# A change to a kernel

A Trainium2 kernel in raw Bass. Each change is traced through the code before it is run; then its result is given, and at the end why.

## The inputs

From the reference program:

~~~python
kernel_name = 'mk_prb_d1_jaxref_r4_b561d4'
_drawn_inputs = setup_inputs
def setup_inputs(seed: int=0):
    np.random.seed(seed)
    _w = jnp.asarray
    def _L0_attn_setup():
        import jax, jax.numpy as jnp
        import numpy as np
        D_MODEL = 512
        NUM_HEADS = 16
        DK = D_MODEL // NUM_HEADS
        key = jax.random.key(seed)
        kx, kq, kk, kv, ko = jax.random.split(key, 5)
        s = 1.0 / np.sqrt(D_MODEL)
        return {'x': jax.random.normal(kx, (4, 512, D_MODEL), dtype=jnp.float32), 'Wq': jax.random.normal(kq, (D_MODEL, D_MODEL), dtype=jnp.float32) * s, 'Wk': jax.random.normal(kk, (D_MODEL, D_MODEL), dtype=jnp.float32) * s, 'Wv': jax.random.normal(kv, (D_MODEL, D_MODEL), dtype=jnp.float32) * s, 'Wo': jax.random.normal(ko, (D_MODEL, D_MODEL), dtype=jnp.float32) * s}
    _L0_attn_in = _L0_attn_setup()
    def _L0_ffn_setup():
        import jax, jax.numpy as jnp
        import numpy as np
        B, S, H, I = (1, 64, 512, 1536)
        def _quantized_matmul(x, w, scale):
            wq = w.astype(jnp.float8_e4m3fn).astype(x.dtype)
            y = jnp.einsum('bsi,io->bso', x, wq)
            return y * scale
        key = jax.random.key(seed)
        ks = jax.random.split(key, 7)
        return {'x': jax.random.normal(ks[0], (B, S, H), dtype=jnp.float32), 'gate_w': jax.random.normal(ks[1], (H, I), dtype=jnp.float32) * 0.02, 'up_w': jax.random.normal(ks[2], (H, I), dtype=jnp.float32) * 0.02, 'down_w': jax.random.normal(ks[3], (I, H), dtype=jnp.float32) * 0.02, 'gate_scale': jax.random.uniform(ks[4], (I,), dtype=jnp.float32, minval=0.5, maxval=1.5), 'up_scale': jax.random.uniform(ks[5], (I,), dtype=jnp.float32, minval=0.5, maxval=1.5), 'down_scale': jax.random.uniform(ks[6], (H,), dtype=jnp.float32, minval=0.5, maxval=1.5)}
    _L0_ffn_in = _L0_ffn_setup()
    _d = {'L0_attn_x': _L0_attn_in['x'], 'L0_attn_Wq': _L0_attn_in['Wq'], 'L0_attn_Wk': _L0_attn_in['Wk'], 'L0_attn_Wv': _L0_attn_in['Wv'], 'L0_attn_Wo': _L0_attn_in['Wo'], 'L0_ffn_gate_w': _L0_ffn_in['gate_w'], 'L0_ffn_up_w': _L0_ffn_in['up_w'], 'L0_ffn_down_w': _L0_ffn_in['down_w'], 'L0_ffn_gate_scale': _L0_ffn_in['gate_scale'], 'L0_ffn_up_scale': _L0_ffn_in['up_scale'], 'L0_ffn_down_scale': _L0_ffn_in['down_scale']}
    _x0 = _d['L0_attn_x']
    _d['L0_attn_x'] = jax.random.normal(jax.random.fold_in(jax.random.key(seed), 1), (4, 1024, 512), dtype=_x0.dtype)
    del _x0
    return _d
def setup_inputs(seed=0):
    import zlib
    import numpy as np
    out = dict(_drawn_inputs(seed))
    spreads = {}
    factors = {}
    for name, (base, spread) in spreads.items():
        noise = np.random.default_rng([zlib.crc32(name.encode()), seed]).standard_normal(out[name].shape)
        drawn = base * np.exp(spread * noise) if base else spread * noise
        out[name] = jnp.asarray(drawn.astype(out[name].dtype))
    for name, factor in factors.items():
        out[name] = (out[name] * factor).astype(out[name].dtype)
    return out
~~~

## The kernel

This version passes the check below. Parts that the changes do not touch are left out, as marked.

~~~python
from contextlib import ExitStack
import concourse.bass as bass
from concourse import mybir
F32 = mybir.dt.float32
F16 = mybir.dt.float16
I32 = mybir.dt.int32
U32 = mybir.dt.uint32
ALU = mybir.AluOpType
ACT = mybir.ActivationFunctionType
AX = mybir.AxisListType
RMAX = bass.bass_isa.ReduceOp.max
ds = bass.ds
P = 128
B, S, D = 4, 1024, 512
H, DK = 16, 32
INNER = 1536
KC = D // P
FC = INNER // P
NH = B * H
TILE = 512
NT = B * S // TILE
NB = TILE // P
QB = S // P
VE = 2 * DK + 2
VN = 2 * DK + 1
HI, LO = 0, 1
TERMS = ((HI, HI), (HI, LO), (LO, HI))
EPS = 1e-5
NEWTON = 3
GUESS = float(0x5F3759DF)
EXP_BITS = 0x7F800000
MSCALE = 1024.0
MASKED = -3.0e38
HEADS_PER_IT = 4
NIT = NH // HEADS_PER_IT
LAG = S // (2 * P)
FT = 2 * P
M_UNITS = ([(i, 0, (i + 1) * P, i) for i in range(4)]
           + [u for i in range(4, 8) for u in ((i, 0, 512, i), (i, 512, (i + 1) * P - 512, i + 4))])
E_UNITS = [[(0, 0, 512)], [(1, 128, 384), (3, 384, 128)], [(2, 256, 256), (6, 768, 256)],
           [(0, 512, 512)], [(1, 512, 512)], [(2, 512, 512)], [(3, 512, 512)],
           [(4, 512, 512)], [(5, 640, 384), (7, 896, 128)]]
NM, NE = len(M_UNITS), len(E_UNITS)
DIAGONAL = {0: 0, 1: 384, 2: 256, 7: 0, 8: 384}
ND = len(DIAGONAL)
def p_column(j, i):
    for u, pieces in enumerate(E_UNITS):
        at = u * 512
        for key, q0, w in pieces:
            if key == j and q0 <= i * P < q0 + w:
                return at + i * P - q0
            at += w
POOL_LOW = (3, 4, 5, 6)
DVE_LOW = tuple(u for u in range(NE) if u not in POOL_LOW)
RING = 6
STEPS = HEADS_PER_IT * NE
def low_parts(units, k):
    return len(units) * (k // NE) + sum(u <= k % NE for u in units)
PV_STEP = {1: (0, 1), 2: (2,), 3: (3,), 5: (4,), 6: (5,), 7: (6,), 8: (7,)}
FFN_STEP = {k: f for f, k in enumerate((0, 2, 5, 7, 9, 12, 14, 16, 19, 21, 23, 26))}
SPLIT_STEP = {9: 0, 15: 1}
TURN_STEP = {11: 0, 16: 1}
PROJ_STEP = {13: 0, 18: 1}
DOWN_STEP = {30: (0, 0), 31: (0, 1), 33: (1, 0), 34: (1, 1)}
def wait(eng, sem, value):
    if isinstance(value, int) and value <= 0:
        return
    eng.wait_ge(sem, value)
def wait_apart(eng, sem, value, counted):
    eng.wait_ge(sem, value)
    if not isinstance(value, int):
        eng.sem_inc(counted, 1)
def prepare(nc, x, weights, ffn, scales, q_dram, k_dram, v_dram, xn_dram, keep, bank):
    wo_t, wg8, wu8, wd8, ident, s_exp, c_out, half_gs, c_ff, ds_row = (
        keep[n] for n in ("wo_t", "wg8", "wu8", "wd8", "ident", "s_exp", "c_out", "half_gs", "c_ff", "ds_row"))
    gate_w, up_w, down_w = ffn
    x_v = x.rearrange("b (u k p) d -> (b u) p k d", k=NB, p=P)
    GC = INNER // 2
    DCOL = D // NT
# ... lines 80 to 82 left out
    with ExitStack() as ctx:
        def sb(name, shape, dt):
            return ctx.enter_context(nc.sbuf_tensor(name, shape, dt))
        def sem(name):
            return ctx.enter_context(nc.semaphore(name))
# ... lines 88 to 149 left out
        LINKS = 4 + 4 * NEWTON
        ROUND_LINKS = 3
        def over_tiles(eng, tile):
            tile(0)
            with eng.Fori(1, NT - 1) as t:
                tile(t)
            tile(NT - 1)
        def has_next(t):
            return not (isinstance(t, int) and t == NT - 1)
        @block.sync
        def _(sp):
            def load_ffn_weights(t):
                for i, src in enumerate((gate_v, up_v)):
                    sp.dma_start(raw[:, i:i + 1, :],
                                 src[ds(t // 2, 1), ds(t % 2, 1)].rearrange("k h p f -> p (k h) f")
                                 ).then_inc(ffw_loaded, 16)
                sp.dma_start(raw[:, 2, :].rearrange("p (c o) -> p c o", c=FC),
                             down_v[ds(t, 1)].rearrange("a p c o -> p (a c) o")).then_inc(ffw_loaded, 16)
# ... lines 168 to 213 left out
            def x_low(t):
                pool.wait_ge(xhi_done, t + 1)
                wait(pool, xt_mm, 4 * t)
                nc.gpsimd.tensor_tensor(x_part[:, LO, :, :], xn[:, :, :], x_part[:, HI, :, :],
                                        ALU.subtract).then_inc(xlo_done, 1)
# ... lines 219 to 226 left out
        def pair_of_pieces(n):
            return bank[(0, 1, 6, 7)[n]][:, :].bitcast(F16).rearrange("p (k o) -> p k o", k=2)
        @block.scalar
        def _(act):
            def x_high(t):
                act.wait_ge(xn_done, t + 1)
                wait(act, xt_mm, 4 * t)
                nc.scalar.copy(x_part[:, HI, :, :], xn[:, :, :]).then_inc(xhi_done, 1)
            def copy_weights(m):
                for n in (0, 2):
                    act.wait_ge(wt_mm, 4 * m + n + 1)
                    nc.scalar.copy(w_t[m][:, n // 2, 0:2, :], pair_of_pieces(n)).then_inc(wt_act, 1)
# ... lines 239 to 268 left out
                def link(ins):
                    done[0] = done[0] + 1
                    ins.then_inc(ln_link, 1)
                    dve.wait_ge(ln_link, done[0])
# ... lines 273 to 295 left out
            def copy_weights(m):
                for n in (1, 3):
                    dve.wait_ge(wt_mm, 4 * m + n + 1)
                    nc.vector.tensor_copy(w_t[m][:, n // 2, 2:4, :], pair_of_pieces(n)).then_inc(wt_dve, 1)
            def step(ins, n):
                ins.then_inc(fin_link, 1)
                dve.wait_ge(fin_link, n)
# ... lines 303 to 387 left out
            def fill(n, part, signal):
                dst = pair_of_pieces(n)
                for k in range(2):
                    for i in range(4):
                        kc = 2 * (n % 2) + k
                        mm = nc.tensor.transpose(dst[:, k, i * P:(i + 1) * P],
                                                 part[:, n // 2, i, kc * P:(kc + 1) * P], ident[:, :])
                mm.then_inc(signal, 1)
# ... lines 396 to 426 left out
def attend(nc, x, out, q_dram, k_dram, v_dram, xn_dram, keep, bank):
    wo_t, wg8, wu8, wd8, ident, s_exp, c_out, half_gs, c_ff, ds_row = (
        keep[n] for n in ("wo_t", "wg8", "wu8", "wd8", "ident", "s_exp", "c_out", "half_gs", "c_ff", "ds_row"))
    x_v = x.rearrange("b (i p) d -> (b i) p d", p=P)
    out_v = out.rearrange("b (i p) d -> (b i) p d", p=P)
    with ExitStack() as ctx:
        def sb(name, shape, dt):
            return ctx.enter_context(nc.sbuf_tensor(name, shape, dt))
        def sem(name):
            return ctx.enter_context(nc.semaphore(name))
# ... lines 437 to 443 left out
        mx = sb("mx", [P, 12], F32)
        m_part = sb("m_part", [P, 16], F16)
        m_row = [sb(f"m_row{i}", [16, P], F16) for i in range(2)]
# ... lines 447 to 451 left out
        a_t = sb("a_t", [P, 2, KC, P], F16)
        xt = sb("xt", [P, 2, KC, FT], F16)
        th = [sb(f"th{i}", [P, FT], F32) for i in range(2)]
        ga = sb("ga", [P, FT], F32)
        fu = [sb(f"fu{i}", [P, FT], F32) for i in range(2)]
        fuse = sb("fuse", [P, 2, FC, FT], F16)
        x_blk = sb("x_blk", [P, 2, D], F32)
        ff_out = sb("ff_out", [P, D], F32)
        res = sb("res", [P, QB, D], F32)
        o_sb = [sb(f"o_sb{i}", [P, D], F32) for i in range(2)]
        st_bank, m_bank = bank[0:2], bank[2:4]
        o_bank, ff_bank, misc = bank[4], bank[5:7], bank[7]
        o_half = o_bank[:, 0:QB // 2 * VN].rearrange("p (i e) -> p i e", e=VN)
        q_loaded = [sem(f"q_loaded{i}") for i in range(4)]
# ... lines 466 to 468 left out
        xb_loaded = sem("xb_loaded")
# ... lines 470 to 472 left out
        mask_set = sem("mask_set")
        m_mm = sem("m_mm")
        m_red = sem("m_red")
        m_link = sem("m_link")
        mt_mm = sem("mt_mm")
        mt_copied = sem("mt_copied")
# ... lines 479 to 483 left out
        p_lo_pool = sem("p_lo_pool")
# ... lines 485 to 495 left out
        res_done = sem("res_done")
# ... lines 497 to 499 left out
        turned = sem("turned")
        op_mm = sem("op_mm")
        o_ready = sem("o_ready")
        dve_waits = sem("dve_waits")
        pool_waits = sem("pool_waits")
        block = ctx.enter_context(nc.Block())
        def over_iterations(eng, step):
            step(0, False)
            with eng.Fori(1, LAG) as it:
                step(it, False)
            with eng.Fori(LAG, NIT) as it:
                step(it, True)
        def load_head(sp, n, i):
            for dst, dram, rows in ((q_st[i], q_dram, (HI, LO, HI)), (k_st[i], k_dram, (HI, HI, LO))):
                for r, w in enumerate(rows):
                    sp.dma_start(dst[r * DK:(r + 1) * DK, :], dram[w, ds(n, 1)].rearrange("a d t -> (a d) t")
                                 ).then_inc(q_loaded[i], 16)
        def load_v(sp, n, i):
            sp.dma_start(v_sb[i][:, :, :], v_dram[ds(n, 1)].rearrange("a p k e -> p (a k) e")
                         ).then_inc(v_loaded[i], 16)
        def take_low(eng, ops, units, it, k, signal):
            if k % NE not in units or (isinstance(it, int) and it == 0 and k < 0):
                return
            s, u = k // NE, k % NE
            at = slice(u * 512, (u + 1) * 512)
            eng.wait_ge(p_hi, STEPS * it + k + 1)
            ops.tensor_tensor(probs[s % 2][:, LO, at], p32[k % RING][:, :], probs[s % 2][:, HI, at],
                              ALU.subtract).then_inc(signal, 1)
        @block.sync
        def _(sp):
            def load_tile(t):
                sp.dma_start(xt[:, :, :, :].rearrange("p w k t -> p (w k) t"),
                             xn_dram[ds(t, 1)].rearrange("a p w k t -> p (a w k) t")).then_inc(xt_loaded, 16)
            def store_row(i, m):
                sp.wait_ge(mt_copied, m)
                sp.dma_start(q_st[i][3 * DK:3 * DK + 2, :], m_row[i % 2][:, :]).then_inc(row_loaded[i], 16)
# ... lines 536 to 541 left out
            def iteration(it, with_out):
                for s in range(HEADS_PER_IT):
                    n = 4 * it + s
                    wait(sp, e_mm, NE * n)
                    load_head(sp, (n + 3) % NH, (s + 3) % 4)
                    wait(sp, pv_mm, 2 * (n - 1))
                    load_v(sp, (n + 2) % NH, (s + 2) % 4)
                    if s == 2:
                        wait(sp, res_done, 2 * it)
                        sp.dma_start(x_blk[:, :, :], x_v[ds(2 * it, 2)].rearrange("a p d -> p a d")
                                     ).then_inc(xb_loaded, 16)
                        if with_out:
                            for i in range(2):
                                store_out(2 * (it - LAG) + i, i, it - LAG)
                    if s == 3:
                        sp.wait_ge(ff_mm, FC * (it + 1))
                        load_tile((it + 1) % NIT)
                    store_row((s + 1) % 4, n + 2)
            def store_out(b, i, r):
                sp.wait_ge(o_ready, 2 * r + i + 1)
                sp.dma_start(out_v[ds(b, 1)].rearrange("a p d -> p (a d)"), o_sb[i][:, :]).then_inc(out_stored[i], 16)
# ... lines 563 to 574 left out
        def _(pool):
# ... lines 576 to 580 left out
            def low_of_fuse(g, f, it):
                pool.wait_ge(fuse_hi, g + 1)
                nc.gpsimd.tensor_tensor(fuse[:, LO, f, :], fu[f % 2][:, :], fuse[:, HI, f, :],
                                        ALU.subtract).then_inc(fuse_lo, 1)
            def iteration(it, with_out):
                for s in range(HEADS_PER_IT):
                    for u in range(NE):
                        if u in DIAGONAL:
                            wait_apart(pool, exp_done, NE * (4 * it + s) + u + 1, pool_waits)
                            blocks = 2 if DIAGONAL[u] else 1
                            step = DIAGONAL[u] or P
                            at = p32[(s * NE + u) % RING][:, :].rearrange("p (b q) -> p b q", q=P)
                            at = at[:, 0:(blocks - 1) * (step // P) + 1:step // P, :]
                            nc.gpsimd.affine_select(out=at, in_=at, compare_op=ALU.is_ge, fill=0.0, base=0,
                                                    pattern=[[0, blocks], [1, P]], channel_multiplier=-1
                                                    ).then_inc(diag_done, 1)
                        take_low(pool, nc.gpsimd, POOL_LOW, it, s * NE + u - 2, p_lo_pool)
                        if s * NE + u - 1 in FFN_STEP:
                            f = FFN_STEP[s * NE + u - 1]
                            low_of_fuse(FC * it + f, f, it)
            over_iterations(pool, iteration)
            for k in (STEPS - 2, STEPS - 1):
                take_low(pool, nc.gpsimd, POOL_LOW, NIT - 1, k, p_lo_pool)
        @block.scalar
        def _(act):
            def take_high(it, k):
                if isinstance(it, int) and it == 0 and k < 0:
                    return
                s, u = k // NE, k % NE
                act.wait_ge(exp_done, STEPS * it + k + 1)
                if u in DIAGONAL:
                    act.wait_ge(diag_done, ND * (HEADS_PER_IT * it + s) + sorted(DIAGONAL).index(u) + 1)
                if u == 0:
                    wait(act, pv_mm, 2 * (HEADS_PER_IT * it + s - 1))
                nc.scalar.copy(probs[s % 2][:, HI, u * 512:(u + 1) * 512], p32[k % RING][:, :]).then_inc(p_hi, 1)
            def iteration(it, with_out):
                for s in range(HEADS_PER_IT):
                    n = HEADS_PER_IT * it + s
                    for u in range(NE):
                        k = s * NE + u
                        e = NE * n + u
                        act.wait_ge(e_mm, e + 1)
                        old = k - RING
                        if old % NE in POOL_LOW:
                            wait(act, p_lo_pool, HEADS_PER_IT * len(POOL_LOW) * it + low_parts(POOL_LOW, old))
                        else:
                            wait(act, p_lo_dve, HEADS_PER_IT * len(DVE_LOW) * it + low_parts(DVE_LOW, old))
                        nc.scalar.activation(p32[k % RING][:, :], st_bank[(s + u) % 2][:, :],
                                             ACT.Exp, scale=s_exp[:, :]).then_inc(exp_done, 1)
                        take_high(it, k - 1)
                        if k in FFN_STEP:
                            f = FFN_STEP[k]
                            g = FC * it + f
                            act.wait_ge(ff_mm, g + 1)
                            wait(act, ga_done, g - 1)
                            nc.scalar.activation(th[f % 2][:, :], ff_bank[f % 2][:, 0:FT], ACT.Tanh,
                                                 scale=half_gs[:, f:f + 1]).then_inc(tanh_done, 1)
                        if k - 1 in FFN_STEP:
                            f = FFN_STEP[k - 1]
                            g = FC * it + f
                            act.wait_ge(fu_done, g + 1)
                            if f == 0:
                                wait(act, down_mm, 2 * it)
                            nc.scalar.copy(fuse[:, HI, f, :], fu[f % 2][:, :]).then_inc(fuse_hi, 1)
# ... lines 645 to 647 left out
        def _(dve):
            def row_maxima(m, units):
                for u in units:
                    i, k0, w, col = M_UNITS[u]
                    if k0 + w == (i + 1) * P:
                        wait_apart(dve, m_mm, NM * m + u + 1, dve_waits)
                    else:
                        dve.wait_ge(m_mm, NM * m + u + 1)
                    src = m_bank[u % 2][:, 0:w]
                    if k0 + w == (i + 1) * P:
                        ins = nc.vector.tensor_tensor_reduce(
                            out=junk[u % 2][:, 0:w], in0=src, in1=mask[:, 512 - w:512], scale=1.0, scalar=MASKED,
                            op0=ALU.add, op1=ALU.max, accum_out=mx[:, col:col + 1])
                    else:
                        ins = nc.vector.tensor_reduce(mx[:, col:col + 1], src, AX.X, ALU.max)
                    ins.then_inc(m_red, 1)
            def split_maxima(m):
                dve.wait_ge(m_red, NM * (m + 1))
                nc.vector.tensor_tensor(mx[:, 4:8], mx[:, 4:8], mx[:, 8:12], ALU.max).then_inc(m_link, 1)
                dve.wait_ge(m_link, 3 * m + 1)
                wait(dve, mt_mm, m)
                nc.vector.tensor_scalar(m_part[:, 0:8], mx[:, 0:8], -1.0 / MSCALE, None, ALU.mult
                                        ).then_inc(m_link, 1)
                dve.wait_ge(m_link, 3 * m + 2)
                nc.vector.scalar_tensor_tensor(m_part[:, 8:16], mx[:, 0:8], -1.0 / MSCALE, m_part[:, 0:8],
                                               ALU.mult, ALU.subtract).then_inc(m_link, 1)
            def copy_row(m, i, last_use):
                dve.wait_ge(mt_mm, m + 1)
                wait(dve, row_loaded[(i + 2) % 4], 16 * last_use)
                nc.vector.tensor_copy(m_row[i % 2][:, :], m_bank[0][0:16, 0:P // 2].bitcast(F16)
                                      ).then_inc(mt_copied, 1)
            def normalise(n, half):
                batch, head = n // H, n % H
                dve.wait_ge(pv_mm, 2 * n + half + 1)
                nc.vector.tensor_copy(o_low[:, :, :], o_half[:, :, 0:DK])
                nc.vector.reciprocal(rsum[:, :], o_half[:, :, 2 * DK]).then_inc(o_link, 1)
                dve.wait_ge(o_link, 4 * n + 2 * half + 1)
                nc.vector.tensor_tensor(o_sum[:, :, :], o_half[:, :, DK:2 * DK], o_low[:, :, :],
                                        ALU.add).then_inc(o_link, 1)
                dve.wait_ge(o_link, 4 * n + 2 * half + 2)
                blocks = slice(half * QB // 2, (half + 1) * QB // 2)
                dst = attn[:, ds(batch % 2, 1), blocks, ds(head * DK, DK)].rearrange("p a i d -> p (a i) d")
                nc.vector.tensor_tensor(dst, o_sum[:, :, :],
                                        rsum[:, :].unsqueeze(2).broadcast_to([P, QB // 2, DK]),
                                        ALU.mult).then_inc(o_done, 1)
            def split_attention(i, r):
                par, blk = (r // 4) % 2, (r % 4) * 2 + i
                src = attn[:, ds(par, 1), ds(blk, 1), :].rearrange("p a i d -> p (a i d)")
                wait(dve, turn_mm, 2 * r + i)
                nc.vector.tensor_copy(a_part[:, HI, :], src).then_inc(split_link, 1)
                dve.wait_ge(split_link, 2 * r + i + 1)
                nc.vector.tensor_tensor(a_part[:, LO, :], src, a_part[:, HI, :], ALU.subtract
                                        ).then_inc(split_done, 1)
            def copy_turned(i, r):
                dve.wait_ge(turn_mm, 2 * r + i + 1)
                nc.vector.tensor_copy(a_t[:, :, :, :].rearrange("p w k t -> p (w k t)"),
                                      misc[:, :].bitcast(F16)).then_inc(turned, 1)
            def add_output(i, r):
                dve.wait_ge(op_mm, 2 * r + i + 1)
                wait(dve, out_stored[i], 16 * r)
                blk = (r % 4) * 2 + i
                nc.vector.scalar_tensor_tensor(
                    o_sb[i][:, :], misc[:, :], c_out[:, 0:1],
                    res[:, ds(blk, 1), :].rearrange("p a d -> p (a d)"), ALU.mult, ALU.add).then_inc(o_ready, 1)
            def add_down(i, it):
                blk = (it % 4) * 2 + i
                dve.wait_ge(down_mm, 2 * it + i + 1)
                nc.vector.tensor_tensor(ff_out[:, :], misc[:, :], ds_row[:, :], ALU.mult).then_inc(dn_link, 1)
                dve.wait_ge(dn_link, 2 * it + i + 1)
                dve.wait_ge(xb_loaded, 16 * (it + 1))
                nc.vector.tensor_tensor(res[:, ds(blk, 1), :].rearrange("p a d -> p (a d)"), ff_out[:, :],
                                        x_blk[:, i, :], ALU.add).then_inc(res_done, 1)
            for i in range(4):
                last = nc.vector.memset(k_st[i][3 * DK:3 * DK + 2, :], MSCALE)
            last.then_inc(ones_set, 1)
            dve.wait_ge(mask_set, 1)
            row_maxima(0, range(NM))
            split_maxima(0)
            copy_row(0, 0, 0)
            def iteration(it, with_out):
                for s in range(HEADS_PER_IT):
                    n = 4 * it + s
                    for u in range(NE):
                        k = s * NE + u
                        if u < NM // 2:
                            row_maxima(n + 1, (2 * u, 2 * u + 1))
                        if u == NM // 2 - 1:
                            split_maxima(n + 1)
                        if u == NM // 2:
                            copy_row(n + 1, (s + 1) % 4, it if s == 0 else it + 1)
                        if k in FFN_STEP:
                            f = FFN_STEP[k]
                            g = FC * it + f
                            dve.wait_ge(tanh_done, g + 1)
                            wait(dve, fu_done, g)
                            nc.vector.scalar_tensor_tensor(ga[:, :], th[f % 2][:, :], 1.0, ff_bank[f % 2][:, 0:FT],
                                                           ALU.add, ALU.mult).then_inc(ga_done, 1)
                            dve.wait_ge(ga_done, g + 1)
                            wait(dve, fuse_lo, g - 1)
                            nc.vector.scalar_tensor_tensor(fu[f % 2][:, :], ff_bank[f % 2][:, FT:2 * FT],
                                                           c_ff[:, f:f + 1], ga[:, :], ALU.mult, ALU.mult
                                                           ).then_inc(fu_done, 1)
                        take_low(dve, nc.vector, DVE_LOW, it, k - 2, p_lo_dve)
                        if u in (3, NE - 1) and not (isinstance(it, int) and n == 0):
                            normalise(n - 1, int(u == NE - 1))
                        if with_out:
                            if k in SPLIT_STEP:
                                split_attention(SPLIT_STEP[k], it - LAG)
                            if k in TURN_STEP:
                                copy_turned(TURN_STEP[k], it - LAG)
                            if k in PROJ_STEP:
                                add_output(PROJ_STEP[k], it - LAG)
                        if k in DOWN_STEP and DOWN_STEP[k][1] == 1:
                            add_down(DOWN_STEP[k][0], it)
            over_iterations(dve, iteration)
            for k in (STEPS - 2, STEPS - 1):
                take_low(dve, nc.vector, DVE_LOW, NIT - 1, k, p_lo_dve)
            for half in range(2):
                normalise(NH - 1, half)
            dve.wait_ge(o_done, 2 * NH)
            with dve.Fori(NIT, NIT + LAG) as it:
                for i in range(2):
                    split_attention(i, it - LAG)
                    copy_turned(i, it - LAG)
                    add_output(i, it - LAG)
        @block.tensor
        def _(pe):
            def maxima_scores(m, i, units):
                rows = slice(0, 3 * DK)
                for u in units:
                    blk, k0, w, _ = M_UNITS[u]
                    wait(pe, m_red, NM * m + u - 1)
                    if u == 0:
                        wait(pe, mt_copied, m)
                    nc.tensor.matmul(m_bank[u % 2][:, 0:w], q_st[i][rows, blk * P:(blk + 1) * P],
                                     k_st[i][rows, k0:k0 + w], start=True, stop=True).then_inc(m_mm, 1)
            def turn_maxima(m):
                pe.wait_ge(m_link, 3 * (m + 1))
                nc.tensor.transpose(m_bank[0][0:16, 0:P // 2].bitcast(F16), m_part[:, :], ident[:, :]
                                    ).then_inc(mt_mm, 1)
            def scores(n, s, u):
                e = NE * n + u
                wait(pe, exp_done, e - 1)
                at = 0
                for j, q0, w in E_UNITS[u]:
                    mm = nc.tensor.matmul(st_bank[(s + u) % 2][:, at:at + w], k_st[s][:, j * P:(j + 1) * P],
                                          q_st[s][:, q0:q0 + w], start=True, stop=True)
                    at += w
                mm.then_inc(e_mm, 1)
            def values(n, s, i):
                if i % (QB // 2) == 0:
                    wait(pe, o_done, 2 * n + i // (QB // 2))
                for j in range(i + 1):
                    at = p_column(j, i)
                    for part in (HI, LO):
                        mm = nc.tensor.matmul(o_half[:, i % (QB // 2), :], probs[s % 2][:, part, at:at + P],
                                              v_sb[s][:, j, 0:VN], start=(j == 0 and part == HI),
                                              stop=(j == i and part == LO))
                if i % (QB // 2) == QB // 2 - 1:
                    mm.then_inc(pv_mm, 1)
            def start_values(n, s, uses, units):
                if units < NE:
                    pe.wait_ge(v_loaded[s], 16 * uses)
                pe.wait_ge(p_lo_dve, len(DVE_LOW) * n + low_parts(DVE_LOW, units - 1))
                if units == NE:
                    pe.wait_ge(p_lo_pool, len(POOL_LOW) * (n + 1))
            def feed_forward(g, f, it):
                if f == 0:
                    pe.wait_ge(xt_loaded, 16 * (it + 1))
                wait(pe, fu_done, g - 1)
                for h, w8 in enumerate((wg8, wu8)):
                    for part in (HI, LO):
                        for kc in range(KC):
                            mm = nc.tensor.matmul(ff_bank[f % 2][:, h * FT:(h + 1) * FT],
                                                  w8[:, kc, f * P:(f + 1) * P], xt[:, part, kc, :],
                                                  start=(part == HI and kc == 0), stop=(part == LO and kc == KC - 1))
                mm.then_inc(ff_mm, 1)
            def down(i, half, it, with_out):
                if half == 0:
                    pe.wait_ge(fuse_lo, FC * (it + 1))
                    if i == 1 or not with_out:
                        wait(pe, res_done, 2 * it + i)
                    else:
                        pe.wait_ge(o_ready, 2 * (it - LAG) + 2)
                for f in range(half * FC // 2, (half + 1) * FC // 2):
                    for part in (HI, LO):
                        mm = nc.tensor.matmul(misc[:, :], fuse[:, part, f, i * P:(i + 1) * P], wd8[:, f, :],
                                              start=(f == 0 and part == HI), stop=(f == FC - 1 and part == LO))
                if half == 1:
                    mm.then_inc(down_mm, 1)
            def turn_attention(i, r, after_down):
                pe.wait_ge(split_done, 2 * r + i + 1)
                if i == 1:
                    pe.wait_ge(o_ready, 2 * r + 1)
                elif after_down is not None:
                    pe.wait_ge(res_done, after_down)
                else:
                    pe.wait_ge(res_done, 2 * NIT)
                    wait(pe, o_ready, 2 * r)
                dst = misc[:, :].bitcast(F16).rearrange("p (w k t) -> p w k t", w=2, k=KC)
                for part in (HI, LO):
                    for kc in range(KC):
                        mm = nc.tensor.transpose(dst[:, part, kc, :], a_part[:, part, kc * P:(kc + 1) * P],
                                                 ident[:, :])
                mm.then_inc(turn_mm, 1)
            def project(i, r):
                pe.wait_ge(turned, 2 * r + i + 1)
                for ap, wp in TERMS:
                    for kc in range(KC):
                        mm = nc.tensor.matmul(misc[:, :], a_t[:, ap, kc, :], wo_t[:, wp, kc, :],
                                              start=((ap, wp) == TERMS[0] and kc == 0),
                                              stop=((ap, wp) == TERMS[-1] and kc == KC - 1))
                mm.then_inc(op_mm, 1)
            pe.wait_ge(ones_set, 1)
            pe.wait_ge(q_loaded[0], 96)
            maxima_scores(0, 0, range(NM))
            turn_maxima(0)
            def iteration(it, with_out):
                for s in range(HEADS_PER_IT):
                    n = 4 * it + s
                    for u in range(NE):
                        k = s * NE + u
                        if u == 0:
                            pe.wait_ge(q_loaded[(s + 1) % 4], 96 * ((it + 1) if s < 3 else (it + 2)))
                        if u < NM // 2:
                            maxima_scores(n + 1, (s + 1) % 4, (2 * u, 2 * u + 1))
                        if u == 0:
                            pe.wait_ge(row_loaded[s], 16 * (it + 1))
                        scores(n, s, u)
                        if not (isinstance(it, int) and n == 0):
                            if u in (1, 5):
                                start_values(n - 1, (s + 3) % 4, it if s == 0 else it + 1, 3 if u == 1 else NE)
                            for i in PV_STEP.get(u, ()):
                                values(n - 1, (s + 3) % 4, i)
                        if u == NM // 2:
                            turn_maxima(n + 1)
                        if k in FFN_STEP:
                            feed_forward(FC * it + FFN_STEP[k], FFN_STEP[k], it)
                        if with_out:
                            if k in TURN_STEP:
                                turn_attention(TURN_STEP[k], it - LAG, 2 * it)
                            if k in PROJ_STEP:
                                project(PROJ_STEP[k], it - LAG)
                        if k in DOWN_STEP:
                            down(*DOWN_STEP[k], it, with_out)
            over_iterations(pe, iteration)
            start_values(NH - 1, 3, NIT, 3)
            start_values(NH - 1, 3, NIT, NE)
            for i in range(QB):
                values(NH - 1, 3, i)
            with pe.Fori(NIT, NIT + LAG) as it:
                for i in range(2):
                    turn_attention(i, it - LAG, None)
                    project(i, it - LAG)
def build(nc, x, wq, wk, wv, wo, gate_w, up_w, down_w, gate_s, up_s, down_s, out):
    q_dram = nc.dram_tensor("q_parts", (2, NH, DK, S), F16, kind="Internal").ap()
    k_dram = nc.dram_tensor("k_parts", (2, NH, DK, S), F16, kind="Internal").ap()
    v_dram = nc.dram_tensor("v_parts", (NH, P, QB, VE), F16, kind="Internal").ap()
    xn_dram = nc.dram_tensor("xn_parts", (NIT, P, 2, KC, FT), F16, kind="Internal").ap()
    with ExitStack() as ctx:
        def sb(name, shape, dt):
            return ctx.enter_context(nc.sbuf_tensor(name, shape, dt))
        bank = [ctx.enter_context(nc.psum_tensor(f"bank{i}", [P, 512], F32)) for i in range(8)]
        keep = {"wo_t": sb("wo_t", [P, 2, KC, D], F16), "wg8": sb("wg8", [P, KC, INNER], F16),
                "wu8": sb("wu8", [P, KC, INNER], F16), "wd8": sb("wd8", [P, FC, D], F16),
                "ident": sb("ident", [P, P], F16), "s_exp": sb("s_exp", [P, 1], F32),
                "c_out": sb("c_out", [P, 1], F32), "half_gs": sb("half_gs", [P, FC], F32),
                "c_ff": sb("c_ff", [P, FC], F32), "ds_row": sb("ds_row", [P, D], F32)}
        prepare(nc, x, (wq, wk, wv, wo), (gate_w, up_w, down_w), (gate_s, up_s, down_s),
                q_dram, k_dram, v_dram, xn_dram, keep, bank)
        attend(nc, x, out, q_dram, k_dram, v_dram, xn_dram, keep, bank)
_INS = ["L0_attn_x", "L0_attn_Wq", "L0_attn_Wk", "L0_attn_Wv", "L0_attn_Wo", "L0_ffn_gate_w", "L0_ffn_up_w",
        "L0_ffn_down_w", "L0_ffn_gate_scale", "L0_ffn_up_scale", "L0_ffn_down_scale"]
def kernel(**inputs):
# ... lines 922 to 927 left out
    for name in _INS:
        a = _np.ascontiguousarray(inputs[name])
        arrays[f"in_{name}"] = a
        args.append(nc.dram_tensor(f"in_{name}", a.shape, _mybir.dt.from_np(a.dtype), kind="ExternalInput").ap())
    args.append(nc.dram_tensor("out_0", (B, S, D), F32, kind="ExternalOutput").ap())
# ... lines 933 to 936 left out
~~~

## The check

Each version is built for the chip and then run in the instruction-level simulator with its race detector on. The run must end, and the outputs must be finite and agree with the reference within bounds. A version can fail by a data race, a semaphore race, a deadlock, NaN or inf, wrong values, a read of memory that it has not written, or a refusal by the build. The simulator fills memory that was never written with NaN and refuses most reads of bytes that still belong to an earlier tile.

## Change 1, to the kernel above

~~~diff
--- before.py
+++ after.py
@@ -50,18 +50,22 @@
             if key == j and q0 <= i * P < q0 + w:
                 return at + i * P - q0
             at += w
-POOL_LOW = (3, 4, 5, 6)
+POOL_LOW = (2, 3, 4, 5, 6, 7)
 DVE_LOW = tuple(u for u in range(NE) if u not in POOL_LOW)
 RING = 6
 STEPS = HEADS_PER_IT * NE
 def low_parts(units, k):
     return len(units) * (k // NE) + sum(u <= k % NE for u in units)
+M_STEP = {1: (0, 1), 2: (2,), 3: (3, 4), 4: (5,), 5: (6, 7), 6: (8,), 7: (9, 10), 8: (11,)}
 PV_STEP = {1: (0, 1), 2: (2,), 3: (3,), 5: (4,), 6: (5,), 7: (6,), 8: (7,)}
-FFN_STEP = {k: f for f, k in enumerate((0, 2, 5, 7, 9, 12, 14, 16, 19, 21, 23, 26))}
+ROW_STEP = 5
+DOWN_STEP = {0: (0, 0), 1: (0, 1), 2: (1, 0), 3: (1, 1)}
+ADD_DOWN_STEP = {2: 0, 4: 1}
+FFN_STEP = {k: f for f, k in enumerate((4, 6, 8, 10, 14, 16, 21, 23, 25, 27, 29, 31))}
 SPLIT_STEP = {9: 0, 15: 1}
-TURN_STEP = {11: 0, 16: 1}
-PROJ_STEP = {13: 0, 18: 1}
-DOWN_STEP = {30: (0, 0), 31: (0, 1), 33: (1, 0), 34: (1, 1)}
+TURN_STEP = {10: 0, 16: 1}
+PROJ_STEP = {11: (0, 0), 12: (0, 1), 18: (1, 0), 19: (1, 1)}
+ADD_OUT_STEP = {13: 0, 20: 1}
 def wait(eng, sem, value):
     if isinstance(value, int) and value <= 0:
         return
@@ -455,7 +459,6 @@
         ga = sb("ga", [P, FT], F32)
         fu = [sb(f"fu{i}", [P, FT], F32) for i in range(2)]
         fuse = sb("fuse", [P, 2, FC, FT], F16)
-        x_blk = sb("x_blk", [P, 2, D], F32)
         ff_out = sb("ff_out", [P, D], F32)
         res = sb("res", [P, QB, D], F32)
         o_sb = [sb(f"o_sb{i}", [P, D], F32) for i in range(2)]
@@ -546,13 +549,11 @@
                     load_head(sp, (n + 3) % NH, (s + 3) % 4)
                     wait(sp, pv_mm, 2 * (n - 1))
                     load_v(sp, (n + 2) % NH, (s + 2) % 4)
+                    if with_out and s in (1, 2):
+                        store_out(2 * (it - LAG) + s - 1, s - 1, it - LAG)
                     if s == 2:
-                        wait(sp, res_done, 2 * it)
-                        sp.dma_start(x_blk[:, :, :], x_v[ds(2 * it, 2)].rearrange("a p d -> p a d")
-                                     ).then_inc(xb_loaded, 16)
-                        if with_out:
-                            for i in range(2):
-                                store_out(2 * (it - LAG) + i, i, it - LAG)
+                        sp.dma_start(res[:, ds(it % 4 * 2, 2), :],
+                                     x_v[ds(2 * it, 2)].rearrange("a p d -> p a d")).then_inc(xb_loaded, 16)
                     if s == 3:
                         sp.wait_ge(ff_mm, FC * (it + 1))
                         load_tile((it + 1) % NIT)
@@ -595,8 +596,8 @@
                                                     pattern=[[0, blocks], [1, P]], channel_multiplier=-1
                                                     ).then_inc(diag_done, 1)
                         take_low(pool, nc.gpsimd, POOL_LOW, it, s * NE + u - 2, p_lo_pool)
-                        if s * NE + u - 1 in FFN_STEP:
-                            f = FFN_STEP[s * NE + u - 1]
+                        if s * NE + u - 3 in FFN_STEP:
+                            f = FFN_STEP[s * NE + u - 3]
                             low_of_fuse(FC * it + f, f, it)
             over_iterations(pool, iteration)
             for k in (STEPS - 2, STEPS - 1):
@@ -628,15 +629,15 @@
                         nc.scalar.activation(p32[k % RING][:, :], st_bank[(s + u) % 2][:, :],
                                              ACT.Exp, scale=s_exp[:, :]).then_inc(exp_done, 1)
                         take_high(it, k - 1)
-                        if k in FFN_STEP:
-                            f = FFN_STEP[k]
+                        if k - 1 in FFN_STEP:
+                            f = FFN_STEP[k - 1]
                             g = FC * it + f
                             act.wait_ge(ff_mm, g + 1)
                             wait(act, ga_done, g - 1)
                             nc.scalar.activation(th[f % 2][:, :], ff_bank[f % 2][:, 0:FT], ACT.Tanh,
                                                  scale=half_gs[:, f:f + 1]).then_inc(tanh_done, 1)
-                        if k - 1 in FFN_STEP:
-                            f = FFN_STEP[k - 1]
+                        if k - 3 in FFN_STEP:
+                            f = FFN_STEP[k - 3]
                             g = FC * it + f
                             act.wait_ge(fu_done, g + 1)
                             if f == 0:
@@ -649,6 +650,8 @@
             def row_maxima(m, units):
                 for u in units:
                     i, k0, w, col = M_UNITS[u]
+                    if u == 0 and not (isinstance(m, int) and m == 0):
+                        wait_apart(dve, m_link, 3 * m, dve_waits)
                     if k0 + w == (i + 1) * P:
                         wait_apart(dve, m_mm, NM * m + u + 1, dve_waits)
                     else:
@@ -674,7 +677,7 @@
             def copy_row(m, i, last_use):
                 dve.wait_ge(mt_mm, m + 1)
                 wait(dve, row_loaded[(i + 2) % 4], 16 * last_use)
-                nc.vector.tensor_copy(m_row[i % 2][:, :], m_bank[0][0:16, 0:P // 2].bitcast(F16)
+                nc.vector.tensor_copy(m_row[i % 2][:, :], misc[0:16, 0:P // 2].bitcast(F16)
                                       ).then_inc(mt_copied, 1)
             def normalise(n, half):
                 batch, head = n // H, n % H
@@ -710,13 +713,12 @@
                     o_sb[i][:, :], misc[:, :], c_out[:, 0:1],
                     res[:, ds(blk, 1), :].rearrange("p a d -> p (a d)"), ALU.mult, ALU.add).then_inc(o_ready, 1)
             def add_down(i, it):
-                blk = (it % 4) * 2 + i
+                at = res[:, ds(it % 4 * 2 + i, 1), :].rearrange("p a d -> p (a d)")
                 dve.wait_ge(down_mm, 2 * it + i + 1)
                 nc.vector.tensor_tensor(ff_out[:, :], misc[:, :], ds_row[:, :], ALU.mult).then_inc(dn_link, 1)
                 dve.wait_ge(dn_link, 2 * it + i + 1)
                 dve.wait_ge(xb_loaded, 16 * (it + 1))
-                nc.vector.tensor_tensor(res[:, ds(blk, 1), :].rearrange("p a d -> p (a d)"), ff_out[:, :],
-                                        x_blk[:, i, :], ALU.add).then_inc(res_done, 1)
+                nc.vector.tensor_tensor(at, ff_out[:, :], at, ALU.add).then_inc(res_done, 1)
             for i in range(4):
                 last = nc.vector.memset(k_st[i][3 * DK:3 * DK + 2, :], MSCALE)
             last.then_inc(ones_set, 1)
@@ -724,19 +726,16 @@
             row_maxima(0, range(NM))
             split_maxima(0)
             copy_row(0, 0, 0)
+            row_maxima(1, range(NM))
             def iteration(it, with_out):
                 for s in range(HEADS_PER_IT):
                     n = 4 * it + s
                     for u in range(NE):
                         k = s * NE + u
-                        if u < NM // 2:
-                            row_maxima(n + 1, (2 * u, 2 * u + 1))
-                        if u == NM // 2 - 1:
+                        if u == 0:
                             split_maxima(n + 1)
-                        if u == NM // 2:
-                            copy_row(n + 1, (s + 1) % 4, it if s == 0 else it + 1)
-                        if k in FFN_STEP:
-                            f = FFN_STEP[k]
+                        if k - 2 in FFN_STEP:
+                            f = FFN_STEP[k - 2]
                             g = FC * it + f
                             dve.wait_ge(tanh_done, g + 1)
                             wait(dve, fu_done, g)
@@ -747,7 +746,10 @@
                             nc.vector.scalar_tensor_tensor(fu[f % 2][:, :], ff_bank[f % 2][:, FT:2 * FT],
                                                            c_ff[:, f:f + 1], ga[:, :], ALU.mult, ALU.mult
                                                            ).then_inc(fu_done, 1)
+                        row_maxima(n + 2, M_STEP.get(u, ()))
                         take_low(dve, nc.vector, DVE_LOW, it, k - 2, p_lo_dve)
+                        if u == ROW_STEP:
+                            copy_row(n + 1, (s + 1) % 4, it if s == 0 else it + 1)
                         if u in (3, NE - 1) and not (isinstance(it, int) and n == 0):
                             normalise(n - 1, int(u == NE - 1))
                         if with_out:
@@ -755,16 +757,18 @@
                                 split_attention(SPLIT_STEP[k], it - LAG)
                             if k in TURN_STEP:
                                 copy_turned(TURN_STEP[k], it - LAG)
-                            if k in PROJ_STEP:
-                                add_output(PROJ_STEP[k], it - LAG)
-                        if k in DOWN_STEP and DOWN_STEP[k][1] == 1:
-                            add_down(DOWN_STEP[k][0], it)
+                            if k in ADD_OUT_STEP:
+                                add_output(ADD_OUT_STEP[k], it - LAG)
+                        if k in ADD_DOWN_STEP and not isinstance(it, int):
+                            add_down(ADD_DOWN_STEP[k], it - 1)
             over_iterations(dve, iteration)
             for k in (STEPS - 2, STEPS - 1):
                 take_low(dve, nc.vector, DVE_LOW, NIT - 1, k, p_lo_dve)
             for half in range(2):
                 normalise(NH - 1, half)
             dve.wait_ge(o_done, 2 * NH)
+            for i in range(2):
+                add_down(i, NIT - 1)
             with dve.Fori(NIT, NIT + LAG) as it:
                 for i in range(2):
                     split_attention(i, it - LAG)
@@ -777,13 +781,11 @@
                 for u in units:
                     blk, k0, w, _ = M_UNITS[u]
                     wait(pe, m_red, NM * m + u - 1)
-                    if u == 0:
-                        wait(pe, mt_copied, m)
                     nc.tensor.matmul(m_bank[u % 2][:, 0:w], q_st[i][rows, blk * P:(blk + 1) * P],
                                      k_st[i][rows, k0:k0 + w], start=True, stop=True).then_inc(m_mm, 1)
             def turn_maxima(m):
                 pe.wait_ge(m_link, 3 * (m + 1))
-                nc.tensor.transpose(m_bank[0][0:16, 0:P // 2].bitcast(F16), m_part[:, :], ident[:, :]
+                nc.tensor.transpose(misc[0:16, 0:P // 2].bitcast(F16), m_part[:, :], ident[:, :]
                                     ).then_inc(mt_mm, 1)
             def scores(n, s, u):
                 e = NE * n + u
@@ -809,8 +811,7 @@
                 if units < NE:
                     pe.wait_ge(v_loaded[s], 16 * uses)
                 pe.wait_ge(p_lo_dve, len(DVE_LOW) * n + low_parts(DVE_LOW, units - 1))
-                if units == NE:
-                    pe.wait_ge(p_lo_pool, len(POOL_LOW) * (n + 1))
+                pe.wait_ge(p_lo_pool, len(POOL_LOW) * n + low_parts(POOL_LOW, units - 1))
             def feed_forward(g, f, it):
                 if f == 0:
                     pe.wait_ge(xt_loaded, 16 * (it + 1))
@@ -822,83 +823,89 @@
                                                   w8[:, kc, f * P:(f + 1) * P], xt[:, part, kc, :],
                                                   start=(part == HI and kc == 0), stop=(part == LO and kc == KC - 1))
                 mm.then_inc(ff_mm, 1)
-            def down(i, half, it, with_out):
+            def down(i, half, it):
                 if half == 0:
                     pe.wait_ge(fuse_lo, FC * (it + 1))
-                    if i == 1 or not with_out:
-                        wait(pe, res_done, 2 * it + i)
-                    else:
-                        pe.wait_ge(o_ready, 2 * (it - LAG) + 2)
+                    pe.wait_ge(*((res_done, 2 * it + 1) if i else (mt_copied, 4 * it + 5)))
                 for f in range(half * FC // 2, (half + 1) * FC // 2):
                     for part in (HI, LO):
                         mm = nc.tensor.matmul(misc[:, :], fuse[:, part, f, i * P:(i + 1) * P], wd8[:, f, :],
                                               start=(f == 0 and part == HI), stop=(f == FC - 1 and part == LO))
                 if half == 1:
                     mm.then_inc(down_mm, 1)
-            def turn_attention(i, r, after_down):
+            def turn_attention(i, r):
                 pe.wait_ge(split_done, 2 * r + i + 1)
-                if i == 1:
-                    pe.wait_ge(o_ready, 2 * r + 1)
-                elif after_down is not None:
-                    pe.wait_ge(res_done, after_down)
-                else:
-                    pe.wait_ge(res_done, 2 * NIT)
-                    wait(pe, o_ready, 2 * r)
                 dst = misc[:, :].bitcast(F16).rearrange("p (w k t) -> p w k t", w=2, k=KC)
                 for part in (HI, LO):
                     for kc in range(KC):
                         mm = nc.tensor.transpose(dst[:, part, kc, :], a_part[:, part, kc * P:(kc + 1) * P],
                                                  ident[:, :])
                 mm.then_inc(turn_mm, 1)
-            def project(i, r):
-                pe.wait_ge(turned, 2 * r + i + 1)
-                for ap, wp in TERMS:
-                    for kc in range(KC):
-                        mm = nc.tensor.matmul(misc[:, :], a_t[:, ap, kc, :], wo_t[:, wp, kc, :],
-                                              start=((ap, wp) == TERMS[0] and kc == 0),
-                                              stop=((ap, wp) == TERMS[-1] and kc == KC - 1))
-                mm.then_inc(op_mm, 1)
+            def project(i, half, r):
+                if half == 0:
+                    pe.wait_ge(turned, 2 * r + i + 1)
+                products = [(ap, wp, kc) for ap, wp in TERMS for kc in range(KC)]
+                for m, (ap, wp, kc) in list(enumerate(products))[half * 6:half * 6 + 6]:
+                    mm = nc.tensor.matmul(misc[:, :], a_t[:, ap, kc, :], wo_t[:, wp, kc, :],
+                                          start=(m == 0), stop=(m == len(products) - 1))
+                if half == 1:
+                    mm.then_inc(op_mm, 1)
             pe.wait_ge(ones_set, 1)
             pe.wait_ge(q_loaded[0], 96)
             maxima_scores(0, 0, range(NM))
             turn_maxima(0)
+            pe.wait_ge(q_loaded[1], 96)
+            maxima_scores(1, 1, range(NM))
             def iteration(it, with_out):
+                first = isinstance(it, int)
+                r = it - LAG
                 for s in range(HEADS_PER_IT):
                     n = 4 * it + s
                     for u in range(NE):
                         k = s * NE + u
                         if u == 0:
-                            pe.wait_ge(q_loaded[(s + 1) % 4], 96 * ((it + 1) if s < 3 else (it + 2)))
-                        if u < NM // 2:
-                            maxima_scores(n + 1, (s + 1) % 4, (2 * u, 2 * u + 1))
-                        if u == 0:
                             pe.wait_ge(row_loaded[s], 16 * (it + 1))
                         scores(n, s, u)
-                        if not (isinstance(it, int) and n == 0):
+                        if u == 1:
+                            pe.wait_ge(q_loaded[(s + 2) % 4], 96 * ((it + 1) if s < 2 else (it + 2)))
+                        maxima_scores(n + 2, (s + 2) % 4, M_STEP.get(u, ()))
+                        if not (first and n == 0):
                             if u in (1, 5):
                                 start_values(n - 1, (s + 3) % 4, it if s == 0 else it + 1, 3 if u == 1 else NE)
                             for i in PV_STEP.get(u, ()):
                                 values(n - 1, (s + 3) % 4, i)
-                        if u == NM // 2:
+                        if u == ROW_STEP:
+                            if s == 0 and not first:
+                                pe.wait_ge(res_done, 2 * it)
+                            elif s in (1, 2) and with_out:
+                                pe.wait_ge(o_ready, 2 * r + s)
+                            else:
+                                pe.wait_ge(mt_copied, n + 1)
                             turn_maxima(n + 1)
                         if k in FFN_STEP:
                             feed_forward(FC * it + FFN_STEP[k], FFN_STEP[k], it)
                         if with_out:
                             if k in TURN_STEP:
-                                turn_attention(TURN_STEP[k], it - LAG, 2 * it)
+                                pe.wait_ge(mt_copied, 4 * it + 2 + TURN_STEP[k])
+                                turn_attention(TURN_STEP[k], r)
                             if k in PROJ_STEP:
-                                project(PROJ_STEP[k], it - LAG)
-                        if k in DOWN_STEP:
-                            down(*DOWN_STEP[k], it, with_out)
+                                project(*PROJ_STEP[k], r)
+                        if k in DOWN_STEP and not first:
+                            down(*DOWN_STEP[k], it - 1)
             over_iterations(pe, iteration)
             start_values(NH - 1, 3, NIT, 3)
             start_values(NH - 1, 3, NIT, NE)
             for i in range(QB):
                 values(NH - 1, 3, i)
+            for step in DOWN_STEP.values():
+                down(*step, NIT - 1)
+            pe.wait_ge(res_done, 2 * NIT)
             with pe.Fori(NIT, NIT + LAG) as it:
                 for i in range(2):
-                    turn_attention(i, it - LAG, None)
-                    project(i, it - LAG)
+                    pe.wait_ge(o_ready, 2 * (it - LAG) + i)
+                    turn_attention(i, it - LAG)
+                    for half in range(2):
+                        project(i, half, it - LAG)
 def build(nc, x, wq, wk, wv, wo, gate_w, up_w, down_w, gate_s, up_s, down_s, out):
     q_dram = nc.dram_tensor("q_parts", (2, NH, DK, S), F16, kind="Internal").ap()
     k_dram = nc.dram_tensor("k_parts", (2, NH, DK, S), F16, kind="Internal").ap()
~~~

### Trace

1. The hunks, in the diff's order:
 - Constants: `POOL_LOW` becomes 2..7, so `DVE_LOW` is (0,1,8). `M_STEP`, `ROW_STEP`, `ADD_DOWN_STEP` and `ADD_OUT_STEP` are new. The FFN, turn, projection and down steps move.
 - `x_blk` goes, and x is loaded straight into `res` (`xb_loaded`). `store_out` splits over s=1,2.
 - Pool's `low_of_fuse` runs 3 steps after the feed-forward, tanh 1 after, and `fuse` HI 3 after.
 - `row_maxima` gains a wait on `m_link`. The row transpose and `copy_row` move from `m_bank[0]` to `misc`.
 - `add_down` works in place in `res`, one iteration late, with a tail.
 - Maxima run two heads ahead, with a prologue for head 1.
 - PE: `start_values` always waits on `p_lo_pool`. `down`, `turn_attention` and `project` change their waits and split. The tail is extended.

2. Users of `misc` on PE in iteration it (with_out), r = it-4:
 - k=0,1: down(0) of it-1.
 - k=2,3: down(1).
 - k=5: turn_maxima(4it+1).
 - k=10: turn_attention(0).
 - k=11,12: project(0).
 - k=14: turn_maxima(4it+2).
 - k=16: turn_attention(1).
 - k=18,19: project(1).
 - k=23 and k=32: turn_maxima.

 No foreign write falls between the two halves of any accumulation, so `start` clears no open group.

3. Does each `misc` write wait for the last reader?
 - down(0) waits `mt_copied` 4(it-1)+5 = 4it+1, which is copy_row(4it) at k=32 of the previous iteration.
 - down(1) waits `res_done` 2(it-1)+1.
 - k=5 waits `res_done` 2it, after add_down(1) at k=4.
 - k=10 waits `mt_copied` 4it+2.
 - project waits `turned`.
 - k=14 waits `o_ready` 2r+1, from add_output at k=13.
 - k=16 waits `mt_copied` 4it+3.
 - k=23 waits `o_ready` 2r+2, from k=20.
 - k=32 waits `mt_copied` n+1 = 4it+4.
 - Without output, k=14 and k=23 wait `mt_copied` 4it+2 and 4it+3.
 - At it=0, s=0 the value is 1, given by copy_row(0).

 Every use has its reader's count.

4. The removed waits of `turn_attention`. Its `res_done` wait also ordered the `res` write before add_output's read. The k=5 wait on `res_done` 2it on the same PE queue now carries that: add_output waits `op_mm`, which follows it. In the tail PE waits `res_done` 32 before the loop, and `o_ready` 2(it-4)+i starts at 24, the number made by r=0..11. Covered.

5. Can the DMA into `res` overwrite rows still needed? At it=4 it writes blocks 0,1, last read by add_output(0/1, r=0) at k=13 and k=20. At s=2 SP first runs `store_out(…, 1, …)`, which waits `o_ready` 2r+2. Iterations 0 to 3 write blocks 0..7 once each, with no earlier user. In-place add_down(i, it-1) waits `xb_loaded` 16·it. Load `it` follows `e_mm` ≥ 9(4it+2), and PE passed `res_done` 2it at k=5 before those scores, so two loads are never in flight against that wait. For it=1 this reads `e_mm` 54 after `res_done` 2. Ordered.

6. Maxima two heads ahead. PE unit u waits `m_red` NM·m+u-1. For m=2, u=0 that is 23, so unit 10 of head 1 has left bank 0; u=1 needs 24. DVE runs the same `M_STEP`. Pair (6,7) needs `m_red` 12m+6, units 0..5, done by u=4. Pair (9,10) needs units 0..8, done by u=6. `mx` is overwritten for n+2 from u=1, after `m_link` 3(n+2), which is split_maxima(n+1) at u=0. Prologue row_maxima(1) waits 3. `m_part` waits `mt_mm` m.

7. Are the heads present? At head n PE waits `q_loaded[(s+2)%4]`, loaded by SP at head n-1. At n=63 it asks slot 1 for 96·17: one prologue load, heads 5..61 (15 loads) and the wrapped head 1 issued at n=62 make 17. At n=62 slot 0 likewise reaches 17. The prologue loads lie partly in lines left out; the passing schedule needs heads 0..2 loaded there, since load_head starts at head 3. The scores need rows 96 and 97 only from `row_loaded[s]`; maxima read rows 0..95, disjoint from the row store. No unwritten read.

8. Low parts. `start_values(…, 3)` waits `p_lo_pool` 6n+1 and `p_lo_dve` 3n+2, covering units 0,1,2. Values i=0..3 need only those: p_column puts (2,2) in unit 2 and (3,3) in unit 1. With NE the counts are 6n+6 and 3n+3. ACT's reuse wait at k=0 has old=-6, u=3: 24it-6+2, exactly the Pool units through 3 of the previous head. Pool at k=0 takes k=-2, unit 7, from `p32[4]`, and 34 % 6 = 4. Its tail handles 34, and DVE's handles 35. Is Pool's new unit 2 masked first? Its HI copy waits `diag_done`, and the low part waits `p_hi`. Both operands are SBUF, legal for GpSimd.

9. Feed-forward. The closest spacing is 2. PE at k_f waits `fu_done` g-1, made by k_f-2. DVE at k_f+2 waits `fuse_lo` g-1, made by k_f-1 or earlier. The last feed-forward is k=31: tanh 32, DVE 33, `fuse` HI and LO at 34, inside the 36 steps. Down at the next k=0 waits `fuse_lo` 12(it'+1). ACT's f=0 copy at k=7 waits `down_mm` 2it, ready after k=3. `th`, `ga` and `fu` keep their reuse waits.

10. Deadlock question on SP: at s=3 it waits `ff_mm` 12(it+1), now k=31, and then stores the row copied at k=32, needed at the next k=0. `load_head` and `load_v` of that head come before the `ff_mm` wait. At s=1,2 the `store_out` waits end at k=13 and 20, before the rows at k=14 and 23. No cycle. PE k=2 waits for add_down(0) on DVE step 2; before it DVE needs maxima unit 2, issued by PE earlier in k=2, and p_hi of step 0, made in ACT step 1. It proceeds.

11. Same-engine read after write: split_attention(0) at k=9 reads `attn` just after normalise at k=8. The Trainium skill's Vector page says a DRAIN does not make this safe without a semaphore. The old step 9 had feed-forward self waits, now moved. Step 9 (u=0) now holds split_maxima, whose `m_link` waits are met only by DVE instructions issued after normalise, with other instructions in between. That replaces the old separation.

12. Tail: down waits `mt_copied` 65; copy_row(0) plus 64 makes 65. DVE finishes normalise, then add_down(0/1, 15), while down(1) waits `res_done` 31. This matches. `project` takes 12 products in halves of 6, starting at 0 and stopping at 11, the same sum in the same order. SP's tail is left out and unchanged.

13. Weighing: no fault was found. The riskiest new access is the DMA of x into `res` blocks, closed by `sp.wait_ge(o_ready, 2 * r + i + 1)` with i=1 ahead of it; next is shared `misc`, closed by the chain in step 3. The forecast is a pass, with leftover risk in the density of the ordering.

Verdict before the run: it passes the check (chance of passing: 84 in 100).

### Result

The version passed the check.

## Why change 1 passed

A near version failed with a data race:

~~~text
RaceCondition: Single-core race (core 0)
WRITE(mx) without proper synchronization with prior op READ(mx) which is DVE instruction #519, but this WRITE is only synchronized with DVE instructions through #518.
Prior Instruction I-4353 : DVE TensorScalarPtr wait:S[m_link]>=5 out=[dt.float16@m_part_set+8:[[16, 128], [1, 8]]] in=[dt.float32@mx_set:[[12, 128], [1, 8]], -0.0009765625, dt.float16@m_part_set:[[16, 128], [1, 8]]] op0=AluOpType.mult reverse0=False op1=AluOpType.subtract reverse1=False apply_transpose=False is_tensor_scalar_addr=False is_scalar_tensor_tensor=True is_tensor_tensor_scan=False negate_second_output=False  update:S[m_link]++1
[cut]
~~~

From that version to this one:

~~~diff
--- before.py
+++ after.py
@@ -651,4 +651,6 @@
                 for u in units:
                     i, k0, w, col = M_UNITS[u]
+                    if u == 0 and not (isinstance(m, int) and m == 0):
+                        wait_apart(dve, m_link, 3 * m, dve_waits)
                     if k0 + w == (i + 1) * P:
                         wait_apart(dve, m_mm, NM * m + u + 1, dve_waits)
@@ -810,6 +812,5 @@
                     pe.wait_ge(v_loaded[s], 16 * uses)
                 pe.wait_ge(p_lo_dve, len(DVE_LOW) * n + low_parts(DVE_LOW, units - 1))
-                if units == NE:
-                    pe.wait_ge(p_lo_pool, len(POOL_LOW) * (n + 1))
+                pe.wait_ge(p_lo_pool, len(POOL_LOW) * n + low_parts(POOL_LOW, units - 1))
             def feed_forward(g, f, it):
                 if f == 0:
~~~

The change runs maxima two heads ahead, so `row_maxima(n + 2, ...)` starts at u=1, just after `split_maxima(n + 1)` at u=0. Both use the single `mx`. Unit 0 writes column 0 while the last operation of `split_maxima` reads `mx[:, 0:8]`.

The line that orders them is `wait_apart(dve, m_link, 3 * m, dve_waits)`. For m=2 it waits for 6, the count after all three increments of `split_maxima(1)`.

The near version lacked it. It also lacked the `p_lo_pool` wait for units 0 to 2 in `start_values`, a separate difference that has no part in `mx` and that the printed message does not report. The message names the reader: a DVE operation with `wait:S[m_link]>=5`, which is 3·1+2, the third operation of `split_maxima(1)`. The printed part does not show the writer, but the next write of `mx` in DVE's order is unit 0 of `row_maxima(2, ...)`. DVE had waited only for `m_link` 5, the second operation, which matches "only synchronized with DVE instructions through #518".

The previous kernel needed no such wait. There `copy_row(n + 1, ...)` waited on `mt_mm` before the next head's maxima, and PE's transpose waits for `m_link` 3(m+1). Moving the maxima ahead of `copy_row` removed that cover.

The deciding rule comes from the message: between two DVE compute instructions, issue order alone does not order a write after an earlier read. Whether the missing wait would corrupt `mx` on a chip is not run.

The trace in hindsight. The forecast was right. Step 6 decided it: "`mx` is overwritten for n+2 from u=1, after `m_link` 3(n+2)". Recounted, `split_maxima(n + 1)` ends at 3(n+2), and the prologue value 3 also holds.

Step 11 is loose: under "Same-engine read after write" it sets `split_attention(0)` against normalise at k=8. At r=0 that call writes blocks 4..7 and the read takes block 0; the overlapping write is at k=3. The `m_link` wait inside `split_maxima` at k=9 covers both.

Step 13 ranks the DMA into `res` as riskiest, while the near run failed on `mx`. Step 7 rests partly on prologue loads in left-out lines; the pass settles them for the simulator.

To carry over. When a software pipeline moves the next producer of a single-buffered tile ahead of the step whose wait used to cover it, check that the first new write still comes after a wait or an explicit drain that covers the last read, such as a wait for that read's own semaphore count, even when both are on the same engine.
